# A change to a kernel

A Trainium2 kernel in Tile for eight cores. Each change is traced through the code before it is run; then its result is given, and at the end why.

## The inputs

From the reference program:

~~~python
kernel_name = 'mk_vit_tower_d1_tok_img1024_r4_64fd41'
~~~

The reference program's inputs, by name, type and shape, before any split over the cores:

~~~text
x: bfloat16 [4, 5, 128, 128]
L0_tok_W: bfloat16 [320, 256]
L0_tok_gamma: bfloat16 [256]
L0_attn_ln_w: bfloat16 [256]
L0_attn_ln_b: bfloat16 [256]
L0_attn_W_qkv: bfloat16 [256, 768]
L0_attn_b_qkv: bfloat16 [768]
L0_attn_W_proj: bfloat16 [256, 256]
L0_attn_b_proj: bfloat16 [256]
L0_ffn_router_w: bfloat16 [256, 8]
L0_ffn_w_in: bfloat16 [8, 256, 256]
L0_ffn_b_in: bfloat16 [8, 256]
L0_ffn_w_out: bfloat16 [8, 256, 256]
L0_ffn_b_out: bfloat16 [8, 256]
~~~

## The kernel

This version passes the check below.

~~~python
from concourse import bass, mybir
from concourse.replica_groups import get_cc_xor_peer_info
F32 = mybir.dt.float32
BF = mybir.dt.bfloat16
FP = mybir.dt.float16
ALU = mybir.AluOpType
ACTF = mybir.ActivationFunctionType
AX = mybir.AxisListType
ET = mybir.EngineType
EPS = 1e-5
SHIFT = 40.0
N = 256
def input_shard_spec():
    return {"x": (("core_a", "core_b"), None, None, None)}
def kernel(tc, ins, outs):
    nc = tc.nc
    V, S, G, T = nc.vector, nc.scalar, nc.gpsimd, nc.tensor
    out = outs[0]
    with (
        tc.sbuf_pool(name="sb", bufs=1) as sb,
        tc.psum_pool(name="pm", bufs=3) as pm,
    ):
        parts = [(0, 4), (4, 6), (6, 8)]
        got = [sb.tile([128, b - a, 256], BF, name="got%d" % a) for a, b in parts]
        mine = got[0][:, 0, :]
        lands = [got[0][:, 1:4, :], got[1][:], got[2][:]]
        with tc.manual_schedule():
            body(nc, tc, sb, pm, ins, mine, lands)
        with tc.collective(replica_groups=[list(range(8))], shared_outs=lands, sems=3) as cc:
            for arm in tc.SwitchCoreId([ET.Pool], n=128):
                r = arm.logical % 8
                if r:
                    to = get_cc_xor_peer_info(arm.logical, r)
                    i = next(i for i, (a, b) in enumerate(parts) if a <= r < b)
                    cc.remote_dma(got[i][:, r - parts[i][0], :], mine, remote_sem=cc.sems[i], pid=to.peer_pid, routing_id=to.peer_routing_id, dma_engine_mask=to.peer_dma_mask)
                else:
                    cc.wait_entry_barrier(synchronizes=[])
                    for i, (a, b) in enumerate(parts):
                        n = sum(get_cc_xor_peer_info(arm.logical + k, k).peer_dma_mask.bit_count() for k in range(max(a, 1), b))
                        cc.wait_inc(cc.sems[i], n, acquire=[lands[i]])
        for (a, b), t in zip(parts, got):
            nc.sync.dma_start(out=out[a // 2:b // 2].rearrange("b (p s) d -> p b (s d)", s=2), in_=t[:].rearrange("p (b s) d -> p b (s d)", s=2))
def body(nc, tc, sb, pm, ins, mine, blank):
    V, S, G, T = nc.vector, nc.scalar, nc.gpsimd, nc.tensor
    def pt(shape, dt=F32):
        return pm.tile(shape, dt, tag="m", name="pmt")
    tiles = {}
    def st(shape, dt, name):
        if name not in tiles:
            tiles[name] = sb.tile(shape, dt, name=name)
        return tiles[name]
    xt = st([40, 16, 128], BF, "xt")
    Wt = st([40, 8, 256], BF, "Wt")
    nc.sync.dma_start(out=Wt[:], in_=ins["L0_tok_W"][:, :].rearrange("(f q) d -> f q d", q=8))
    for c in range(5):
        (nc.sync, nc.sync, nc.scalar, nc.scalar, nc.gpsimd)[c].dma_start(out=xt[8 * c:8 * c + 8], in_=ins["x"][0, c].rearrange("(h p) w -> p h w", p=8))
    gbc = st([128, 256], BF, "gbc")
    nc.sync.dma_start(out=gbc[:], in_=ins["L0_tok_gamma"][:].rearrange("(a b) -> a b", a=1).to_broadcast([128, 256]))
    cols = st([128, 6, 2], BF, "cols")
    def colload(i, ap, eng=nc.sync):
        with nc.allow_non_contiguous_dma("column"):
            eng.dma_start(out=cols[:, i, :], in_=ap.rearrange("(c p) -> p c", p=128))
    colload(0, ins["L0_tok_gamma"][:], nc.scalar)
    S.preload_act_table_set("natural_log_exp_and_others")
    wqkv = st([128, 2, 768], BF, "wqkv")
    nc.sync.dma_start(out=wqkv[:], in_=ins["L0_attn_W_qkv"][:, :].rearrange("(c p) n -> p c n", p=128))
    colload(1, ins["L0_attn_ln_w"][:])
    wp = st([128, 2, 256], BF, "wp")
    nc.sync.dma_start(out=wp[:], in_=ins["L0_attn_W_proj"][:, :].rearrange("(c p) n -> p c n", p=128))
    colload(2, ins["L0_attn_ln_b"][:])
    rw = st([128, 2, 8], BF, "rw")
    nc.sync.dma_start(out=rw[:], in_=ins["L0_ffn_router_w"][:, :].rearrange("(c p) n -> p c n", p=128))
    colload(3, ins["L0_attn_b_qkv"][0:256])
    colload(4, ins["L0_attn_b_qkv"][512:768])
    colload(5, ins["L0_attn_b_proj"][:])
    win = st([128, 8, 2, 256], BF, "win")
    wout = st([128, 8, 2, 256], BF, "wout")
    bin16 = st([128, 128], BF, "bin16")
    bout = st([128, 256], BF, "bout")
    for c in range(2):
        nc.sync.dma_start(out=win[:, :, c, :], in_=ins["L0_ffn_w_in"][:, c * 128:(c + 1) * 128, :].rearrange("e p n -> p e n"))
    for c in range(2):
        nc.sync.dma_start(out=wout[:, :, c, :], in_=ins["L0_ffn_w_out"][:, c * 128:(c + 1) * 128, :].rearrange("e p n -> p e n"))
    gate = st([128, 128], FP, "gate")
    wz = st([128, 512], BF, "wz")
    V.memset(wz[:], 0.0)
    V.memset(bout[:], 0.0)
    V.memset(bin16[:], 0.0)
    nc.sync.dma_start(out=bout[0:8, :], in_=ins["L0_ffn_b_out"][:, :])
    nc.sync.dma_start(out=bin16[0:16, :], in_=ins["L0_ffn_b_in"][:, :].rearrange("e (c n) -> (e c) n", n=128))
    idF = st([128, 128], FP, "idF")
    V.memset(idF[:], 0.0)
    Cm = st([128, 2, 265], FP, "Cm")
    V.memset(Cm[:, :, 0:256], -1.0 / N)
    V.memset(Cm[:, :, 264:265], 1.0 / N)
    mk = st([128, 2, 4], F32, "mk")
    V.memset(mk[:], 1.0)
    inv = st([128, 128], BF, "inv")
    V.memset(inv[:], 1.0 / N)
    inve = st([128, 128], BF, "inve")
    V.memset(inve[:], EPS * EPS / N)
    mh = st([128, 2], F32, "mh")
    V.memset(mh[:], -0.5)
    e3c = st([128, 1], F32, "e3c")
    V.memset(e3c[:], EPS ** 3)
    shc = st([128, 1], F32, "shc")
    V.memset(shc[:], -SHIFT)
    one1 = st([1, 1], F32, "one1")
    V.memset(one1[:], 1.0)
    va = st([128, 2, 16, 17], BF, "va")
    V.memset(va[:, :, :, 16:17], 1.0)
    pid = nc.partition_id(engines=[ET.DVE])
    own = pid % 2
    G.affine_select(out=idF[:], in_=idF[:], pattern=[[-1, 128]], compare_op=ALU.not_equal, fill=1.0, base=0, channel_multiplier=1)
    for c in range(2):
        blk = Cm[:, c, c * 128:(c + 1) * 128]
        G.affine_select(out=blk, in_=blk, pattern=[[-1, 128]], compare_op=ALU.not_equal, fill=255.0 / N, base=0, channel_multiplier=1)
    G.affine_select(out=mk[:], in_=mk[:], pattern=[[-16, 2], [-32, 4]], compare_op=ALU.is_ge, fill=0.0, base=0, channel_multiplier=1)
    G.affine_select(out=mk[:], in_=mk[:], pattern=[[16, 2], [32, 4]], compare_op=ALU.is_ge, fill=0.0, base=15, channel_multiplier=-1)
    wqm = st([128, 2, 2, 256], BF, "wqm")
    G.memset(wqm[:], 0.0)
    G.memset(gate[:], 0.0)
    for t in blank:
        G.memset(t, 0.0)
    for par in range(2):
        G.tensor_copy(out=wqm[:, :, par].rearrange("p c (h s e) -> p c h s e", s=2, e=16)[:, :, :, par], in_=wqkv[:, :, 0:256].rearrange("p c (h s e) -> p c h s e", s=2, e=16)[:, :, :, par])
    ind = st([128, 16, 128], BF, "ind")
    G.tensor_copy(out=ind[:], in_=idF[:, 0:16].unsqueeze(2).to_broadcast([128, 16, 128]))
    mask = st([128, 2], F32, "mask")
    pwpool = tc.psum_pool(name="pw", bufs=1)
    pwp = pwpool.__enter__()
    pw = pwp.tile([128, 512], F32, tag="m", name="pw")
    def warm(n, cols=512):
        for _ in range(n):
            T.matmul(out=pw[:, 0:cols], lhsT=wz[:, 0:128], rhs=wz[:, 0:cols], start=True, stop=True)
    warm(7)
    warm(1, 192)
    colf = st([128, 6, 2], F32, "colf")
    gs = st([128, 2], F32, "gs")
    ct = st([128, 2], F32, "ct")
    CGC = st([128, 2, 265], FP, "CGC")
    V.tensor_reduce(out=gs[:, 0:1], in_=gbc[:], axis=AX.X, op=ALU.add)
    V.tensor_copy(out=colf[:, 0, :], in_=cols[:, 0, :])
    V.tensor_scalar(out=gs[:, 1:2], in0=gs[:, 0:1], scalar1=1.0 / (N * N), scalar2=None, op0=ALU.mult)
    V.tensor_scalar(out=ct[:], in0=colf[:, 0, :], scalar1=-1.0 / N, scalar2=gs[:, 1:2], op0=ALU.mult, op1=ALU.add)
    for c in range(2):
        V.tensor_scalar(out=CGC[:, c, 0:256], in0=gbc[:], scalar1=-1.0 / N, scalar2=ct[:, c:c + 1], op0=ALU.mult, op1=ALU.add)
        blk = CGC[:, c, c * 128:(c + 1) * 128]
        V.scalar_tensor_tensor(out=blk, in0=idF[:], scalar=colf[:, 0, c:c + 1], in1=blk, op0=ALU.mult, op1=ALU.add)
    V.tensor_scalar(out=CGC[:, :, 264:265], in0=ct[:].unsqueeze(2), scalar1=-1.0, scalar2=None, op0=ALU.mult)
    tb = st([128, 2, 2, 128], FP, "tb")
    tbf = tb[:].rearrange("p c a t -> p c (a t)")
    xv = xt[:].rearrange("f h w -> f (h w)").rearrange("f (t s q) -> f q s t", s=2, q=8)
    psA = tc.psum_pool(name="psA", bufs=4)
    pa = psA.__enter__()
    pT = [pt([128, 256]) for _ in range(2)]
    pu = [pa.tile([128, 512], F32, tag="s", name="pu") for _ in range(2)]
    pc = [pa.tile([128, 512], F32, tag="s", name="pc") for _ in range(2)]
    for d in range(2):
        for q in range(8):
            T.matmul(out=pT[d][:].rearrange("p (a t) -> p a t", a=2), lhsT=Wt[:, q, d * 128:(d + 1) * 128], rhs=xv[:, q], start=(q == 0), stop=(q == 7))
        S.copy(out=tbf[:, d], in_=pT[d][:])
    for k in range(2):
        T.matmul(out=pc[0][:, 0:256], lhsT=Cm[:, k, 0:128], rhs=tbf[:, k], start=(k == 0), stop=(k == 1))
        for c in range(2):
            T.matmul(out=pu[c][:, 0:256], lhsT=CGC[:, k, c * 128:(c + 1) * 128], rhs=tbf[:, k], start=(k == 0), stop=(k == 1))
        T.matmul(out=pc[1][:, 0:256], lhsT=Cm[:, k, 128:256], rhs=tbf[:, k], start=(k == 0), stop=(k == 1))
    ucl = st([128, 2, 256], FP, "ucl")
    sqU = st([128, 2, 256], BF, "sqU")
    sqT = st([128, 2, 256], BF, "sqT")
    uown = st([128, 2, 128], FP, "uown")
    town = st([128, 2, 128], FP, "town")
    sqo = st([128, 2, 2, 128], BF, "sqo")
    def own_copy(dst, src):
        V.tensor_copy(out=dst, in_=src[:, :, bass.ds(own * 128, 128)])
    def squ(c):
        S.activation(out=sqU[:, c], in_=pu[c][:, 0:256], func=ACTF.Square, scale=float((1 + EPS) ** 0.5))
    cc0 = st([128, 256], FP, "cc0")
    def ucl_(c):
        V.tensor_scalar(out=ucl[:, c], in0=pu[c][:, 0:256], scalar1=colf[:, 1, c:c + 1], scalar2=None, op0=ALU.mult)
    V.tensor_copy(out=colf[:, 1, :], in_=cols[:, 1, :])
    V.tensor_copy(out=cc0[:], in_=pc[0][:, 0:256])
    V.tensor_tensor(out=sqT[:, 0], in0=cc0[:], in1=cc0[:], op=ALU.mult)
    squ(0)
    squ(1)
    S.activation(out=sqT[:, 1], in_=pc[1][:, 0:256], func=ACTF.Square)
    V.tensor_reduce(out=mask[:], in_=mk[:], axis=AX.X, op=ALU.add)
    V.tensor_copy(out=colf[:, 2:6, :], in_=cols[:, 2:6, :])
    ucl_(0)
    ucl_(1)
    own_copy(uown[:], ucl)
    pbc = pw[:, 0:4]
    for j in range(4):
        for c in range(2):
            o0 = (128 * j) if j < 2 else (512 + 128 * (j - 2))
            T.matmul(out=pbc[:, j:j + 1], lhsT=wqkv[:, c, o0:o0 + 128], rhs=cols[:, 2, c:c + 1], start=(c == 0), stop=(c == 1))
    bqv = st([128, 4], F32, "bqv")
    bqm = st([128, 2, 2], FP, "bqm")
    pst = pw[:, 6:8]
    for i, M in ((0, Cm), (1, CGC)):
        for b in range(2):
            for c in range(2):
                T.matmul(out=pw[:, 16 + 16 * i + 8 * b:24 + 16 * i + 8 * b], lhsT=M[:, c, 128 * b:128 * b + 128], rhs=rw[:, c, :], start=(c == 0), stop=(c == 1))
    pwt = pt([128, 2, 256])
    for d in range(2):
        for c in range(2):
            T.matmul(out=pwt[:, d, 128 * c:128 * c + 128], lhsT=wp[:, c, 128 * d:128 * d + 128], rhs=idF[:], start=True, stop=True)
    wpT = st([128, 2, 256], BF, "wpT")
    S.copy(out=wpT[:], in_=pwt[:])
    V.tensor_tensor(out=bqv[:], in0=pbc, in1=colf[:, 3:5, :].rearrange("p a b -> p (a b)"), op=ALU.add)
    own_copy(sqo[:, 0], sqU)
    V.tensor_tensor(out=bqm[:], in0=bqv[:, 0:2].unsqueeze(2).to_broadcast([128, 2, 2]), in1=mask[:].unsqueeze(1).to_broadcast([128, 2, 2]), op=ALU.mult)
    V.tensor_copy(out=Cm[:, :, 256:264], in_=pw[:, 16:32].rearrange("p (b n) -> p b n", b=2))
    V.tensor_copy(out=CGC[:, :, 256:264], in_=pw[:, 32:48].rearrange("p (b n) -> p b n", b=2))
    WpC = st([128, 2, 265], FP, "WpC")
    wm = st([128, 2], F32, "wm")
    wj = st([128, 2, 256], BF, "wj")
    pb = pt([128, 256])
    pk = pt([128, 2, 256])
    pq = pt([128, 2, 2, 128])
    s2bc = st([128, 256], F32, "s2bc")
    lnv = st([128, 256], F32, "lnv")
    kT = st([128, 2, 256], FP, "kT")
    def kmm(g, c):
        T.matmul(out=pk[:, g], lhsT=wqkv[:, c, 256 + 128 * g:384 + 128 * g], rhs=ucl[:, c], start=(c == 0), stop=(c == 1))
    T.matmul(out=pb[:], lhsT=inve[:], rhs=sqT[:, 0], start=True, stop=False)
    T.matmul(out=pb[:], lhsT=inv[:], rhs=sqU[:, 0], start=False, stop=False)
    T.matmul(out=pb[:], lhsT=inv[:], rhs=sqU[:, 1], start=False, stop=False)
    T.matmul(out=pb[:], lhsT=inve[:], rhs=sqT[:, 1], start=False, stop=True)
    S.activation(out=lnv[:], in_=pb[:], func=ACTF.Ln, bias=e3c[:])
    S.activation(out=s2bc[:], in_=lnv[:], func=ACTF.Exp, scale=-0.5)
    psA.__exit__(None, None, None)
    psB = tc.psum_pool(name="psB", bufs=2, reuse_waits="tile")
    ps = psB.__enter__()
    for g in range(2):
        for c in range(2):
            kmm(g, c)
    for g in range(2):
        for par in range(2):
            for c in range(2):
                T.matmul(out=pq[:, g, par], lhsT=wqm[:, c, par, 128 * g:128 * g + 128], rhs=uown[:, c], start=(c == 0), stop=(c == 1))
    m = st([128, 4], F32, "m")
    rt = st([128, 2], F32, "rt")
    qx = st([128, 2, 2, 128], FP, "qx")
    sown = s2bc[:, bass.ds(own * 128, 128)].unsqueeze(1).to_broadcast([128, 2, 128])
    def qx_(g):
        V.tensor_tensor(out=qx[:, g], in0=pq[:, g], in1=sown, op=ALU.mult)
    def kt_(g):
        V.tensor_tensor(out=kT[:, g], in0=pk[:, g], in1=s2bc[:], op=ALU.mult)
    s2c = st([128, 2], F32, "s2c")
    res = st([128, 265], FP, "res")
    kt_(0)
    qx_(0)
    for c in range(2):
        S.activation(out=wj[:, c], in_=wp[:, c, :], func=ACTF.Identity, scale=-1.0 / N, accum_out=wm[:, c:c + 1])
    own_copy(sqo[:, 1], sqT)
    own_copy(town[:], tbf)
    sts = st([128, 2], F32, "sts")
    kt_(1)
    qx_(1)
    for c in range(2):
        V.tensor_scalar(out=WpC[:, c, 0:256], in0=wp[:, c, :], scalar1=wm[:, c:c + 1], scalar2=None, op0=ALU.add)
    V.tensor_scalar(out=WpC[:, :, 264:265], in0=wm[:].unsqueeze(2), scalar1=-1.0, scalar2=None, op0=ALU.mult)
    bvp = st([128, 2, 2], FP, "bvp")
    V.tensor_copy(out=bvp[:, 0], in_=bqv[:, 2:4])
    V.tensor_copy(out=bvp[:, 1], in_=colf[:, 5, :])
    P = st([128, 4, 2, 2, 2, 128], BF, "P")
    o = st([128, 256], FP, "o")
    oT = st([128, 2, 128], FP, "oT")
    den = st([128, 16], F32, "den")
    def scores(u):
        g, a = u // 2, u % 2
        s = ps.tile([128, 2, 2, 2, 128], F32, tag="s", name="sc")
        for kc in range(2):
            for b in range(2):
                i = 2 * a + b
                T.matmul(out=s[:, b, kc], lhsT=kT[32 * i:32 * i + 32, g, kc * 128:(kc + 1) * 128],
                         rhs=bqm[32 * i:32 * i + 32, g].unsqueeze(2).to_broadcast([32, 2, 128]), start=True, stop=False)
            for b in range(2):
                i = 2 * a + b
                T.matmul(out=s[:, b, kc].rearrange("p a t -> p (a t)"), lhsT=kT[32 * i:32 * i + 32, g, kc * 128:(kc + 1) * 128],
                         rhs=qx[32 * i:32 * i + 32, g].rearrange("p a t -> p (a t)"), start=False, stop=True)
        S.activation(out=P[:, u], in_=s[:], func=ACTF.Exp, scale=0.25, bias=shc[:])
    def av(u):
        po = pt([128, 4, 17])
        for j in range(4):
            for kc in range(2):
                T.matmul(out=po[:, j, :], lhsT=P[:, u, j // 2, kc, j % 2, :], rhs=va[:, kc, 4 * u + j, :], start=(kc == 0), stop=(kc == 1))
        return po
    def norm(u, po):
        dn = den[:, 4 * u:4 * u + 4]
        V.reciprocal(out=dn, in_=po[:, :, 16])
        V.tensor_tensor(out=o[:, 64 * u:64 * u + 64].rearrange("p (h e) -> p h e", e=16), in0=po[:, :, 0:16],
                        in1=dn.unsqueeze(2).to_broadcast([128, 4, 16]), op=ALU.mult)
    def trans(c):
        pot = pt([128, 128], FP)
        T.transpose(out=pot[:], in_=o[:, 128 * c:128 * c + 128], identity=idF[:])
        V.tensor_copy(out=oT[:, c, :], in_=pot[:])
    scores(0)
    scores(1)
    for n in range(2):
        for c in range(2):
            T.matmul(out=pst[:, n:n + 1], lhsT=sqo[:, n, c], rhs=inv[:, 0:1], start=(c == 0), stop=(c == 1))
    for half in range(2):
        T.matmul(out=pw[:, half:half + 1], lhsT=s2bc[0:1, half * 128:half * 128 + 128], rhs=one1[:], start=True, stop=True)
    pv = pt([128, 2, 256])
    for half in range(2):
        for c in range(2):
            T.matmul(out=pv[:, half, :], lhsT=ucl[:, c, half * 128:half * 128 + 128], rhs=wqkv[:, c, 512:768], start=(c == 0), stop=(c == 1))
    V.tensor_scalar(out=rt[:, 0:1], in0=pst[:, 1:2], scalar1=EPS, scalar2=None, op0=ALU.add)
    V.tensor_copy(out=s2c[:], in_=pw[:, 0:2])
    V.tensor_copy(out=sts[:], in_=pst)
    V.tensor_scalar(out=m[:, 2:3], in0=rt[:, 0:1], scalar1=EPS, scalar2=None, op0=ALU.mult)
    V.tensor_scalar(out=rt[:, 1:2], in0=sts[:, 0:1], scalar1=1.0 / (1 + EPS), scalar2=m[:, 2:3], op0=ALU.mult, op1=ALU.add)
    for half in range(2):
        V.tensor_scalar(out=va[:, half, :, 0:16], in0=pv[:, half, :].rearrange("p (h e) -> p h e", e=16), scalar1=s2c[:, half:half + 1], scalar2=None, op0=ALU.mult)
    G.tensor_tensor(out=m[:, 0:2], in0=rt[:], in1=mh[:, 0:2], op=ALU.pow)
    G.tensor_tensor(out=m[:, 3:4], in0=m[:, 0:1], in1=m[:, 1:2], op=ALU.add)
    scores(2)
    prw = pt([128, 288])
    pr = prw[:, 0:265]
    for b in range(2):
        for c in range(2):
            T.matmul(out=prw[:, 272 + 8 * b:280 + 8 * b], lhsT=wpT[:, c, 128 * b:128 * b + 128], rhs=Cm[:, c, 256:264], start=(c == 0), stop=(c == 1))
    for c in range(2):
        T.matmul(out=pr, lhsT=town[:, c], rhs=CGC[:, c, :], start=(c == 0), stop=(c == 1))
    scores(3)
    V.tensor_scalar(out=res[:, 0:264], in0=pr[:, 0:264], scalar1=m[:, 3:4], scalar2=None, op0=ALU.mult)
    V.tensor_scalar(out=res[:, 264:265], in0=pr[:, 264:265], scalar1=m[:, 0:1], scalar2=None, op0=ALU.mult)
    V.tensor_copy(out=WpC[:, :, 256:264], in_=prw[:, 272:288].rearrange("p (b n) -> p b n", b=2))
    S.preload_act_table_set("gelu_apprx_tanh_and_others")
    po = [av(0), av(1)]
    norm(0, po[0])
    norm(1, po[1])
    def residual():
        py = pt([128, 265])
        T.matmul(out=py[:], lhsT=idF[:], rhs=res[:], start=True, stop=False)
        for c in range(2):
            T.matmul(out=py[:], lhsT=bvp[:, 0, c:c + 1].to_broadcast([128, 128]), rhs=WpC[:, c, :], start=False, stop=False)
            T.matmul(out=py[:], lhsT=bvp[:, 1, c:c + 1].to_broadcast([128, 128]), rhs=Cm[:, c, :], start=False, stop=False)
        return py
    def project(py, c):
        T.matmul(out=py[:], lhsT=oT[:, c, :], rhs=WpC[:, c, :], start=False, stop=(c == 1))
    py = residual()
    norm(2, av(2))
    po3 = av(3)
    warm(1)
    norm(3, po3)
    trans(0)
    trans(1)
    project(py, 0)
    psB.__exit__(None, None, None)
    psC = tc.psum_pool(name="psC", bufs=4, reuse_waits="tile")
    pep = psC.__enter__()
    def ffn(py, pes, warming):
        h2 = st([128, 256], FP, "h2")
        junk = st([128, 256], BF, "junk")
        ss = st([128, 4], F32, "ss")
        dg = st([128, 128], FP, "dg")
        gx = st([128, 5, 8], F32, "gx")
        top, ld, th, ex, gm = [gx[:, i, :] for i in range(5)]
        sm = st([128, 2], F32, "sm")
        S.activation(out=junk[:], in_=py[:, 0:256], func=ACTF.Square, scale=1.0 / 16, accum_out=ss[:, 0:1])
        V.tensor_scalar(out=ss[:, 1:2], in0=ss[:, 0:1], scalar1=EPS, scalar2=None, op0=ALU.add)
        G.tensor_tensor(out=ss[:, 2:3], in0=ss[:, 1:2], in1=mh[:, 0:1], op=ALU.pow)
        V.max(out=top, in_=py[:, 256:264])
        V.tensor_copy(out=h2[:], in_=py[:, 0:256])
        V.tensor_scalar(out=ld, in0=py[:, 256:264], scalar1=gx[:, 0, 0:1], scalar2=-0.5, op0=ALU.subtract, op1=ALU.mult)
        V.tensor_scalar(out=gm, in0=py[:, 256:264], scalar1=gx[:, 0, 1:2], scalar2=None, op0=ALU.is_ge)
        V.tensor_copy(out=ss[:, 3:4], in_=py[:, 264:265])
        V.tensor_scalar(out=dg[:], in0=idF[:], scalar1=ss[:, 2:3], scalar2=None, op0=ALU.mult)
        S.activation(out=th, in_=ld, func=ACTF.Tanh, scale=ss[:, 2:3])
        x2T = st([128, 2, 128], BF, "x2T")
        px = [pt([128, 128]) for _ in range(2)]
        for c in range(2):
            T.matmul(out=px[c][:], lhsT=h2[:, c * 128:(c + 1) * 128], rhs=dg[:], start=True, stop=True)
        if warming:
            warm(1, 256)
        ph = [pt([128, 128]), pwp.tile([128, 128], F32, tag="m", name="ph1")]
        for h in range(2):
            T.matmul(out=ph[h][:], lhsT=idF[:], rhs=h2[:, 128 * h:128 * h + 128], start=True, stop=False)
        V.tensor_scalar(out=ld, in0=th, scalar1=1.0, scalar2=None, op0=ALU.add)
        V.reciprocal(out=ex, in_=ld)
        V.tensor_copy(out=x2T[:, 0, :], in_=px[0][:])
        S.copy(out=x2T[:, 1, :], in_=px[1][:])
        V.tensor_scalar(out=th, in0=ex, scalar1=-0.5, scalar2=0.0, op0=ALU.add, op1=ALU.add, accum_out=sm[:, 0:1])
        V.reciprocal(out=sm[:, 1:2], in_=sm[:, 0:1])
        V.scalar_tensor_tensor(out=gate[:, 0:8], in0=th, scalar=sm[:, 1:2], in1=gm, op0=ALU.mult, op1=ALU.mult)
        hT = st([128, 8, 2, 128], BF, "hT")
        hg = st([128, 8, 2, 128], BF, "hg")
        gT = st([128, 128], FP, "gT")
        def inproj(n):
            for e in range(2):
                for c in range(2):
                    for k in range(2):
                        T.matmul(out=pes[n][:, e, c, :], lhsT=win[:, 2 * n + e, k, c * 128:(c + 1) * 128], rhs=x2T[:, k, :], start=False, stop=(e == 1 and c == 1 and k == 1))
            S.activation(out=hT[:, 2 * n:2 * n + 2], in_=pes[n][:], func=ACTF.Gelu_apprx_tanh)
        def bcast(i):
            t = pt([128, 4, 128])
            for j in range(4):
                T.matmul(out=t[:, j, :], lhsT=gate[:, 4 * i + j:4 * i + j + 1].to_broadcast([128, 128]), rhs=idF[:], start=True, stop=True)
            return t
        def weigh(t, e, k):
            V.tensor_tensor(out=hg[:, e:e + k], in0=hT[:, e:e + k], in1=t[:, e % 4:e % 4 + k].unsqueeze(2).to_broadcast([128, k, 2, 128]), op=ALU.mult)
        inproj(0)
        inproj(1)
        g0 = bcast(0)
        inproj(2)
        inproj(3)
        g1 = bcast(1)
        pgt = pep.tile([128, 128], FP, tag="s", name="pgt")
        T.transpose(out=pgt[:], in_=gate[:], identity=idF[:])
        weigh(g0, 0, 2)
        weigh(g0, 2, 2)
        weigh(g1, 4, 2)
        V.tensor_copy(out=gT[:], in_=pgt[:])
        weigh(g1, 6, 1)
        weigh(g1, 7, 1)
        def half(h):
            return slice(128 * h, 128 * h + 128)
        def outproj(e, h):
            for c in range(2):
                T.matmul(out=ph[h][:], lhsT=hg[:, e, c, :], rhs=wout[:, e, c, half(h)], start=False, stop=(e == 7 and c == 1))
        for e in range(8):
            if e == 7:
                for h in range(2):
                    T.matmul(out=ph[h][:], lhsT=gT[:], rhs=bout[:, half(h)], start=False, stop=False)
            for h in range(2):
                outproj(e, h)
        S.activation(out=mine[:, half(0)], in_=ph[0][:], func=ACTF.Identity, bias=ss[:, 3:4])
        V.tensor_scalar(out=mine[:, half(1)], in0=ph[1][:], scalar1=ss[:, 3:4], scalar2=None, op0=ALU.add)
    def binit():
        pe = pep.tile([128, 2, 2, 128], F32, tag="s", name="pe")
        q = len(pes)
        pes.append(pe)
        T.matmul(out=pe[:].rearrange("p e c t -> p (e c t)"), lhsT=bin16[:], rhs=ind[:, 4 * q:4 * q + 4].rearrange("k j t -> k (j t)"), start=True, stop=False)
    pes = []
    binit()
    project(py, 1)
    binit()
    okm = st([128, 16], F32, "okm")
    okn = st([128, 16], F32, "okn")
    okc = st([128, 1], BF, "okc")
    oki = st([1, 1], mybir.dt.int32, "oki")
    pok = pt([128, 1])
    V.tensor_scalar(out=okm[:], in0=den[:], scalar1=1e-30, scalar2=None, op0=ALU.is_ge)
    V.scalar_tensor_tensor(out=okn[:], in0=den[:], scalar=1e30, in1=okm[:], op0=ALU.is_le, op1=ALU.mult, accum_out=okc[:])
    T.matmul(out=pok[:], lhsT=inv[:], rhs=okc[:], start=True, stop=True)
    V.tensor_scalar(out=oki[:], in0=pok[0:1, :], scalar1=float(N), scalar2=None, op0=ALU.mult)
    for _ in range(2):
        binit()
    warm(4)
    ffn(py, pes, True)
    val = nc.values_load(oki[0:1, 0:1], engines=[ET.PE, ET.DVE, ET.Activation, ET.Pool], min_val=0, max_val=2048)
    with tc.If(val < 2048, preferred_fallthrough_block=False):
        S.preload_act_table_set("natural_log_exp_and_others")
        qb = st([128, 2, 2, 128], FP, "qb")
        V.tensor_tensor(out=qb[:], in0=qx[:], in1=bqm[:].unsqueeze(3).to_broadcast([128, 2, 2, 128]), op=ALU.add)
        mx = st([128, 2], F32, "mx")
        P2 = st([128, 256], BF, "P2")
        P2T = st([128, 2, 128], BF, "P2T")
        for h in range(16):
            g, i, par = h // 8, h % 8 // 2, h % 2
            s = pt([128, 256])
            T.matmul(out=s[:], lhsT=qb[32 * i:32 * i + 32, g, par, :], rhs=kT[32 * i:32 * i + 32, g, :], start=True, stop=True)
            V.tensor_reduce(out=mx[:, 0:1], in_=s[:], axis=AX.X, op=ALU.max)
            V.tensor_scalar(out=mx[:, 1:2], in0=mx[:, 0:1], scalar1=-0.25, scalar2=None, op0=ALU.mult)
            S.activation(out=P2[:], in_=s[:], func=ACTF.Exp, scale=0.25, bias=mx[:, 1:2])
            pt2 = pt([128, 2, 128])
            for kc in range(2):
                T.matmul(out=pt2[:, kc], lhsT=P2[:, 128 * kc:128 * kc + 128], rhs=idF[:], start=True, stop=True)
            V.tensor_copy(out=P2T[:], in_=pt2[:])
            po = pt([128, 17])
            for kc in range(2):
                T.matmul(out=po[:], lhsT=P2T[:, kc, :], rhs=va[:, kc, h, :], start=(kc == 0), stop=(kc == 1))
            V.reciprocal(out=den[:, h:h + 1], in_=po[:, 16:17])
            V.tensor_scalar(out=o[:, 16 * h:16 * h + 16], in0=po[:, 0:16], scalar1=den[:, h:h + 1], scalar2=None, op0=ALU.mult)
        S.preload_act_table_set("gelu_apprx_tanh_and_others")
        py = residual()
        for c in range(2):
            trans(c)
        for c in range(2):
            project(py, c)
        pes = []
        for _ in range(4):
            binit()
        ffn(py, pes, False)
    psC.__exit__(None, None, None)
    pwpool.__exit__(None, None, None)
~~~

## The check

Each version is built for the chip and then run in the instruction-level simulator with its race detector on. The run must end, and the outputs must be finite and agree with the reference within bounds. A version can fail by a data race, a semaphore race, a deadlock, NaN or inf, wrong values, a read of memory that it has not written, or a refusal by the build. The simulator fills memory that was never written with NaN and refuses most reads of bytes that still belong to an earlier tile. Tile gives a tile its slot at its first write; tiles of one tag take their slots in the order in which the code first writes them, while other ready work may be reordered; a deadlock over slots is found when the kernel is built.

## Change 1, to the kernel above

~~~diff
--- before.py
+++ after.py
@@ -20,12 +20,15 @@
         tc.sbuf_pool(name="sb", bufs=1) as sb,
         tc.psum_pool(name="pm", bufs=3) as pm,
     ):
-        parts = [(0, 4), (4, 6), (6, 8)]
+        parts = [(1, 4), (4, 6), (6, 8)]
+        mine_t = sb.tile([128, 256], BF, name="mine")
         got = [sb.tile([128, b - a, 256], BF, name="got%d" % a) for a, b in parts]
-        mine = got[0][:, 0, :]
-        lands = [got[0][:, 1:4, :], got[1][:], got[2][:]]
+        mine = mine_t[:]
+        lands = [t[:] for t in got]
+        rows = out.rearrange("b (s p) d -> p (b s) d", s=2)
         with tc.manual_schedule():
             body(nc, tc, sb, pm, ins, mine, lands)
+        nc.sync.dma_start(out=rows[:, 0], in_=mine)
         with tc.collective(replica_groups=[list(range(8))], shared_outs=lands, sems=3) as cc:
             for arm in tc.SwitchCoreId([ET.Pool], n=128):
                 r = arm.logical % 8
@@ -36,10 +39,10 @@
                 else:
                     cc.wait_entry_barrier(synchronizes=[])
                     for i, (a, b) in enumerate(parts):
-                        n = sum(get_cc_xor_peer_info(arm.logical + k, k).peer_dma_mask.bit_count() for k in range(max(a, 1), b))
+                        n = sum(get_cc_xor_peer_info(arm.logical + k, k).peer_dma_mask.bit_count() for k in range(a, b))
                         cc.wait_inc(cc.sems[i], n, acquire=[lands[i]])
         for (a, b), t in zip(parts, got):
-            nc.sync.dma_start(out=out[a // 2:b // 2].rearrange("b (p s) d -> p b (s d)", s=2), in_=t[:].rearrange("p (b s) d -> p b (s d)", s=2))
+            nc.sync.dma_start(out=rows[:, a:b], in_=t[:])
 def body(nc, tc, sb, pm, ins, mine, blank):
     V, S, G, T = nc.vector, nc.scalar, nc.gpsimd, nc.tensor
     def pt(shape, dt=F32):
@@ -150,7 +153,7 @@
     V.tensor_scalar(out=CGC[:, :, 264:265], in0=ct[:].unsqueeze(2), scalar1=-1.0, scalar2=None, op0=ALU.mult)
     tb = st([128, 2, 2, 128], FP, "tb")
     tbf = tb[:].rearrange("p c a t -> p c (a t)")
-    xv = xt[:].rearrange("f h w -> f (h w)").rearrange("f (t s q) -> f q s t", s=2, q=8)
+    xv = xt[:].rearrange("f h w -> f (h w)").rearrange("f (s t q) -> f q s t", s=2, q=8)
     psA = tc.psum_pool(name="psA", bufs=4)
     pa = psA.__enter__()
     pT = [pt([128, 256]) for _ in range(2)]
@@ -361,8 +364,7 @@
         top, ld, th, ex, gm = [gx[:, i, :] for i in range(5)]
         sm = st([128, 2], F32, "sm")
         S.activation(out=junk[:], in_=py[:, 0:256], func=ACTF.Square, scale=1.0 / 16, accum_out=ss[:, 0:1])
-        V.tensor_scalar(out=ss[:, 1:2], in0=ss[:, 0:1], scalar1=EPS, scalar2=None, op0=ALU.add)
-        G.tensor_tensor(out=ss[:, 2:3], in0=ss[:, 1:2], in1=mh[:, 0:1], op=ALU.pow)
+        G.scalar_tensor_tensor(out=ss[:, 2:3], in0=ss[:, 0:1], scalar=EPS, in1=mh[:, 0:1], op0=ALU.add, op1=ALU.pow)
         V.max(out=top, in_=py[:, 256:264])
         V.tensor_copy(out=h2[:], in_=py[:, 0:256])
         V.tensor_scalar(out=ld, in0=py[:, 256:264], scalar1=gx[:, 0, 0:1], scalar2=-0.5, op0=ALU.subtract, op1=ALU.mult)
~~~

### Trace

**Step 1. The hunks.**
- Hunk 1: `parts` starts at 1. `mine` becomes its own tile `mine_t` [128,256] BF, `got[0]` shrinks from four blocks to three, and `lands` becomes all three whole tiles. `rows` views `out` with the half index outermost. A new `nc.sync.dma_start(out=rows[:, 0], in_=mine)` stands between the body and the collective.
- Hunk 2: the count runs over `range(a, b)`, and the last stores become `rows[:, a:b]` from `t[:]`.
- Hunk 3: `xv` splits tokens as `(s t q)` instead of `(t s q)`.
- Hunk 4: a Vector add into `ss[:, 1:2]` and a Pool pow become one Pool `scalar_tensor_tensor` into `ss[:, 2:3]`.

**Step 2. Receive blocks.** Does every r still find a block? `next(i ... if a <= r < b)` is evaluated only for r = 1..7. r=1 gives i=0 and column 1-1=0. r=3 gives i=0, column 2. r=4 gives i=1, column 0. r=7 gives i=2, column 1. The tiles hold 3, 2 and 2 blocks, so all columns are in bounds and distinct. r=0 never enters that branch.

**Step 3. The counts.** Old `range(max(0, 1), 4)` is 1, 2, 3; new `range(1, 4)` is 1, 2, 3. The others are 4, 5 and 6, 7 in both versions. The same masks are summed for the same semaphores, so each wait still needs every sender of its block. The number of semaphores is three either way.

**Step 4. Space and names.** `got[0]` falls from 4·512 = 2048 bytes to 1536, and `mine_t` adds 512, so the tile bytes do not grow. The names are now `got1`, `got4`, `got6` and `mine`; `st` in the body creates no tile with any of these names. No slot is shared in the pool with `bufs=1`.

**Step 5. First writes.** `for t in blank: G.memset(t, 0.0)` covers `lands`, which are now the complete tiles, so the last stores read written bytes on every core, including cores where nothing arrives. `mine` is written by `S.activation(out=mine[:, half(0)], ...)` and `V.tensor_scalar(out=mine[:, half(1)], ...)`: columns 0..127 and 128..255, the whole tile.

**Step 6. Layout of tokens.** `xt` is flattened to 16·128 = 2048 elements per f, which is 256 tokens of 8. Old: token n = 2t+s. New: n = 128s+t. The slice `xv[:, q]` is [40, s, t] with steps 1024 and 8, and offset q. Largest offset: 1024 + 8·127 + 7 = 2047, inside the row. Its shape matches the output view `p (a t) -> p a t` with a=2, t=128. The later steps stay along the partition.

Does anything downstream use the old interleaving? `own * 128` picks block a=own of the 256 columns, so the core now owns tokens 128·own..128·own+127. Keys and values use the same `ucl` columns: `kT` by `kc * 128`, `pv` by `half * 128`, and `s2c` by the same halves. The sum over keys is indifferent to order, and `va` and `P` both follow that order. No positional tensor is loaded. The permutation is therefore consistent, and only the output rows need to follow.

**Step 7. Output rows.** `out` holds four images, as the old `out[a // 2:b // 2]` with b=8 shows. In `"b (s p) d -> p (b s) d"`, s=2, the step of b is 256·256 = 65536 and that of s is 128·256 = 32768. Since 65536 = 2·32768, `(b s)` merges to one dimension of 8 with step 32768. Block r is image r//2, half r%2. Sender r has `own = r % 2` and placed its data at block r, so r=1 goes to image 0, tokens 128..255; r=6 goes to image 3, tokens 0..127. Block 0 is tokens 0..127 of image 0, from `mine` on core 0. This agrees with step 6. Hunks 1 to 3 belong together and none of them is left half done.

Shapes: `rows[:, 0]` is [128,256], as is `mine`; `rows[:, 1:4]` is [128,3,256], as is `got[0][:]`. Old code sliced `out` before rearranging it, new code rearranges `out` directly. Bass gives rearrange on an access pattern, and `outs[0]` is presumably one; the printed lines do not show its type.

**Step 8. The new store.** Is `nc.sync.dma_start(out=rows[:, 0], in_=mine)` ordered after the writers? It stands outside `manual_schedule`, after the body, and Tile tracks the read-after-write on `mine_t`. Its writers include the second `ffn` in `tc.If(val < 2048, ...)`, whose value is loaded on PE, DVE, Activation and Pool only, not on SP. The wait must hold whichever branch runs. Tile generates all semaphores and treats the block as a unit; how it exports completion to an engine outside the block is not printed. Nothing here shows a gap.

The `cc.remote_dma` on Pool also reads `mine`: two reads do not conflict. Remote writes arrive at core 0 in `got` only. The four DRAM destinations are disjoint blocks 0, 1..3, 4..5 and 6..7. No later instruction rewrites `mine`, so no write-after-read exists.

**Step 9. The Pool instruction.** `G.scalar_tensor_tensor(out=ss[:, 2:3], in0=ss[:, 0:1], scalar=EPS, in1=mh[:, 0:1], op0=ALU.add, op1=ALU.pow)` computes (ss0 + EPS)^(-0.5), since `mh` is memset to -0.5. This is the former pair of operations in the same order, in fp32. All operands are in SBUF, so the PSUM ban for GpSimd is met; shapes are [128,1] each.

Is it legal on Pool? `G.tensor_tensor(... op=ALU.pow)` already runs there, and `ALU.add` with an immediate is ordinary. The Trainium skill does not say whether Pool takes the scalar-tensor-tensor form; this stays the open risk of refusal.

Its input comes from `accum_out=ss[:, 0:1]` on ScalarE, a cross-engine dependency Tile waits for. `ss[:, 1:2]` loses its only writer; its only reader was the removed pow. `ss[:, 2:3]` is read by `dg` and the Tanh scale, both after this line. The neighbour on Vector is now `V.max`, which reads `py` only.

Pool reads partitions its own cores hold; `mh` was written by Vector long before. No core of Pool reads what another wrote.

**Step 10. Forecast.** No count, index or layout disagrees. The riskiest new access is the SP store of `mine`, closed by Tile's dependency on the two writes to `mine[:, half(...)]`; the remaining doubts are the Pool `scalar_tensor_tensor` form, a possible refusal, and the wait past the If. The forecast is that the version passes.

Verdict before the run: it passes the check (chance of passing: 74 in 100).

### Result

The version was refused by the build.

~~~text
ValueError: I-517: Engine Pool is invalid for TensorScalarPtr instruction. Must be DVE. A scalar_tensor_tensor runs only on the Vector engine (DVE), and the compiler refuses the program. Use nc.vector.scalar_tensor_tensor
~~~

## Trying a fix

Step 9 left this refusal open. I-517 rejects Pool for TensorScalarPtr, the instruction that `G.scalar_tensor_tensor` into `ss[:, 2:3]` becomes. It is the only such Pool call printed. Two `G.tensor_tensor` calls, add then pow, keep Vector out of the chain, given an EPS column.

~~~diff
--- before.py
+++ after.py
@@ -107,4 +107,6 @@
     e3c = st([128, 1], F32, "e3c")
     V.memset(e3c[:], EPS ** 3)
+    epc = st([128, 1], F32, "epc")
+    V.memset(epc[:], EPS)
     shc = st([128, 1], F32, "shc")
     V.memset(shc[:], -SHIFT)
@@ -365,5 +367,6 @@
         sm = st([128, 2], F32, "sm")
         S.activation(out=junk[:], in_=py[:, 0:256], func=ACTF.Square, scale=1.0 / 16, accum_out=ss[:, 0:1])
-        G.scalar_tensor_tensor(out=ss[:, 2:3], in0=ss[:, 0:1], scalar=EPS, in1=mh[:, 0:1], op0=ALU.add, op1=ALU.pow)
+        G.tensor_tensor(out=ss[:, 1:2], in0=ss[:, 0:1], in1=epc[:], op=ALU.add)
+        G.tensor_tensor(out=ss[:, 2:3], in0=ss[:, 1:2], in1=mh[:, 0:1], op=ALU.pow)
         V.max(out=top, in_=py[:, 256:264])
         V.tensor_copy(out=h2[:], in_=py[:, 0:256])
~~~

Both Pool forms already run in the kernel, as the pow into `m[:, 0:2]` and the add into `m[:, 3:4]`, so I-517 should be gone. The added `epc` is one fp32 column, written before both calls of `ffn`, and each Pool core reads only partitions it wrote. The refusal came before any simulation, so the row view of `out` or the store of `mine` may still hide a fault; that is the larger remaining risk. Chance of passing: 85 in 100.

The patched version passed the check.

The run confirms that the build accepts both Pool calls and that the version passes; it was not run on a chip. The patch cures the fault. It gives up the single fused instruction for two on Pool, plus `epc` and its memset. "each Pool core reads only partitions it wrote" is false: Vector writes `epc` and `mh`, ScalarE writes `ss[:, 0:1]`.

## Why change 1 failed

The rule comes from the message: a `scalar_tensor_tensor` runs only on Vector. The engine alone decides; operands, shapes and memories play no part. Before the change a `V.tensor_scalar` added `EPS` and a `G.tensor_tensor` took the power, two forms that build on their engines. The kernel's other `scalar_tensor_tensor` calls, for the `CGC` block, `okn` and `gate[:, 0:8]`, are all issued on `V`.

On a chip. The build refuses this version, so no program exists and nothing reaches a chip.

The trace in hindsight. Step 9 named the right line but weighed it too lightly. It asked "Is it legal on Pool?", answered from the ALU operators, "`G.tensor_tensor(... op=ALU.pow)` already runs there, and `ALU.add` with an immediate is ordinary", and left the form itself as an open risk. Legal operators were taken as evidence for a different instruction.

The printed code held a warning, though no proof: every `scalar_tensor_tensor` of the passing kernel is issued on `V`, and in `ffn` the add and the power were two instructions, the add on Vector and the power on Pool. Whoever knows the builder's rule settles it from that one line.

Step 10 called the store of `mine` the riskiest new access and listed the new pair of engine and instruction among the remaining doubts; the order should have been reversed. The patched version keeps the new blocks, counts, layout and store and passes, which agrees with the conclusions of steps 2 to 8 as far as one check shows.

To carry over. When a change fuses two instructions or moves one to another engine, check that the engine accepts that instruction form; its acceptance of the same ALU operators in `tensor_tensor` does not show this. A `scalar_tensor_tensor` belongs on Vector, not on Pool.
